# A change to a kernel

A Trainium2 kernel in raw Bass for eight cores. Each change is traced through the code before it is run; then its result is given, and at the end why.

## The inputs

From the reference program:

~~~python
kernel_name = 'mk_flamingo_gated_d4_seqx_r8_3bc8b9'
~~~

The reference program's inputs, by name, type and shape, before any split over the cores:

~~~text
x: float32 [16, 64, 512]
ctx_4096: float32 [16, 64, 512]
mask_1x1xSxS2_ff0: float32 [1, 1, 64, 64]
g_xattn: float32 [4]
g_ffn: float32 [4]
L0_xattn_Wq: float32 [512, 512]
L0_xattn_bq: float32 [512]
L0_xattn_Wk: float32 [512, 512]
L0_xattn_bk: float32 [512]
L0_xattn_Wv: float32 [512, 512]
L0_xattn_bv: float32 [512]
L0_ffn_router_w: float32 [8, 512]
L0_ffn_router_b: float32 [8]
L0_ffn_A: float32 [8, 16, 512]
L0_ffn_Bm: float32 [8, 512, 16]
L1_xattn_Wq: float32 [512, 512]
L1_xattn_Wk: float32 [512, 128]
L1_xattn_Wv: float32 [512, 128]
L1_xattn_Wo: float32 [512, 512]
L1_ffn_W: float32 [512, 512]
L1_ffn_bias: float32 [512]
L1_ffn_A: float32 [16, 16, 512]
L1_ffn_Bf: float32 [16, 512, 16]
L1_ffn_coeffs: float32 [16]
L1_ffn_scales: float32 [16]
L2_xattn_q_proj_w: float32 [4096, 512]
L2_xattn_k_proj_w: float32 [1024, 512]
L2_xattn_v_proj_w: float32 [1024, 512]
L2_xattn_o_proj_w: float32 [512, 4096]
L2_xattn_q_norm_w: float32 [128]
L2_xattn_k_norm_w: float32 [128]
L2_ffn_w_gate: float32 [1376, 512]
L2_ffn_w_up: float32 [1376, 512]
L2_ffn_w_down: float32 [512, 1376]
L3_xattn_Wq: float32 [1536, 512]
L3_xattn_Wk: float32 [384, 512]
L3_xattn_Wv: float32 [384, 512]
L3_xattn_Wo: float32 [512, 1536]
L3_ffn_w_gate_up: float32 [2752, 512]
L3_ffn_w_down: float32 [512, 1376]
~~~

## The kernel

This version passes the check below. Parts that the changes do not touch are left out, as marked.

~~~python
from contextlib import ExitStack
import numpy as np
import concourse.bass as bass
from concourse import mybir
F32 = mybir.dt.float32
F32R = mybir.dt.float32r
ALU = mybir.AluOpType
ACT = mybir.ActivationFunctionType
AX = mybir.AxisListType
CORES = 8
P = 128
B, S, D = 16, 64, 512
TOK = B * S
T = TOK // P
KC = D // P
HALF = TOK // 2
OWN_B = B // CORES
assert OWN_B * S == P and T == CORES
EPS = 1e-5
# ... lines 20 to 22 left out
E_BUFS = 3
F0_E, F0_R, F0_SCALING = 8, 16, 8.0 / 16
F0_N = F0_E + P
L1_KV, L1_REP, L1_HD = 8, 4, 16
F1_ER = 256
FF = 1376
FF_CUTS = [(0, 512), (512, 512), (1024, FF - 1024)]
FF_BLOCKS = -(-FF // P)
REP = 4
L2_KV, L2_HD = 8, 128
L3_KV, L3_HD = 4, 96
L3_KVD = L3_KV * L3_HD
PIECE = 2048
# ... lines 36 to 45 stand in the diff
    down = [(f"d{c}", 2, -(-n // P) * D) for c, (_, n) in enumerate(FF_CUTS)]
    return gate_up + down
FF_PIECES = ff_pieces()
# ... lines 49 to 56 left out
    for layer, groups in ((2, L2_KV), (3, L3_KV)):
# ... lines 58 to 60 left out
    at = queue.index(("ring", "l2q6"))
# ... lines 62 to 82 left out
def carve(region, sizes, at=0):
    parts = {}
    for name, shape in sizes.items():
        n = int(np.prod(shape))
        part = region[:, at:at + n]
        if len(shape) > 1:
            axes = "abcd"[:len(shape)]
            part = part.rearrange(f"p ({' '.join(axes)}) -> p {' '.join(axes)}", **dict(zip(axes, shape)))
        parts[name] = part
        at += n
    return parts, at
class Ring:
    def __init__(self, psum, banks, ready, drained):
        self.psum, self.banks, self.ready, self.drained = psum, banks, ready, drained
        self.at, self.n = {}, 0
    def fill(self, pe, key):
        n, depth = self.n, len(self.banks)
        self.at[key] = n
        self.n += 1
        if n >= depth:
            pe.wait_ge(self.drained[n % depth], n // depth)
        return self.psum[:, self.banks[n % depth], :]
    def filled(self, eng, key):
        n = self.at[key]
        eng.wait_ge(self.ready, n + 1)
        return self.psum[:, self.banks[n % len(self.banks)], :]
    def bank(self, key):
        return self.psum[:, self.banks[self.at[key] % len(self.banks)], :]
    def out(self, key):
        return self.drained[self.at[key] % len(self.banks)]
    def copied(self, eng, key):
        n, depth = self.at[key], len(self.banks)
        eng.wait_ge(self.drained[n % depth], n // depth + 1)
def build(nc, x_d, ctx_d, l0w_d, stream_d, f2_d, params_d, consts_d, out):
# ... lines 117 to 124 left out
    with ExitStack() as top:
        def sb(name, shape, dt=F32, scope=top):
            return scope.enter_context(nc.sbuf_tensor(name, shape, dt))
        def sem(name):
            return top.enter_context(nc.semaphore(name))
        psum = top.enter_context(nc.psum_tensor("psum", [P, 8, 512], F32))
        X = sb("X", [P, D])
        xn = sb("xn", [P, 2, D])
        xT = sb("xT", [P, KC, P])
        ctx_own = sb("ctx_own", [P, KC, P])
# ... lines 135 to 137 left out
        ln_stats = sb("ln_stats", [P, T, 6])
        ln_mv = sb("ln_mv", [P, T, 2])
# ... lines 140 to 145 stand in the diff
        er_w = sb("er_w", [P, 2])
        qk_norm = sb("qk_norm", [P, 1])
# ... lines 148 to 159 left out
        A_COLS, B_COLS = 20 * TOK, 17 * TOK + TOK // 2
        with ExitStack() as s:
            area_a = sb("area_a", [P, A_COLS], F32, s)
# ... lines 163 to 185 left out
        l2_k, l2_v, l2_vs, l2_kr, l2_sq, l2_kss, l2_kms, l2_rk = (m[n] for n in ("l2_k", "l2_v", "l2_vs", "l2_kr", "l2_sq", "l2_kss", "l2_kms", "l2_rk"))
        l1, a1 = carve(area_a, {"k": (2, P), "vt": (P,), "v": (OWN_B, 4, 2 * L1_HD), "q": (L1_REP, P), "d": (4, 2 * L1_REP, S),
                                "pt": (4, L1_REP, P), "o": (L1_REP, P), "gb": (D,),
                                "mx": (4, 8), "sm": (4, 8), "rs": (4, 8)}, a0)
        f0, _ = carve(area_a, {"h": (P,), "logit": (F0_E,), "p": (F0_E,), "m": (1,), "beats": (F0_E, F0_E), "ties": (F0_E, F0_E),
# ... lines 191 to 194 left out
        f1, a1f = carve(area_a, {"at": (2, D)}, a1)
# ... lines 196 to 198 left out
        l2, a5 = carve(area_a, {"q": (L2_KV, REP, P), "qs": (TURN_LAG + 1, REP, L2_HD), "d": (2, REP, S), "pt": (2, 2, P), "o": (2, REP, P), "sq": (REP, L2_HD),
                                "ss": (L2_KV, REP), "rms": (L2_KV, REP), "rq": (L2_KV, REP), "mx": (2, REP), "sm": (2, REP), "rs": (2, REP)}, a0)
# ... lines 201 to 210 stand in the diff
        def const(name):
            at, n = CONST[name]
            return consts[:, at:at + n]
        def param(name):
            at, n = PARAM[name]
            return params[:, at:at + n]
        ident_in, consts_in, params_in, more_params_in, own_in = (sem(n) for n in ("ident_in", "consts_in", "params_in", "more_params_in", "own_in"))
        x_in = [sem(f"x_in{i}") for i in range(2)]
        ctx_in_sem = [sem(f"ctx_in{i}") for i in range(2 * KC)]
        wk_in_sem = [sem(f"wk_in{i}") for i in range(KC)]
        wq_in_sem = [sem(f"wq_in{i}") for i in range(2)]
        ring_in = [sem(f"ring_in{i}") for i in range(SLOTS)]
# ... lines 223 to 228 stand in the diff
        l0_below_ready, l0_f_ready, l0_part_ready, l0_fs_ready, l0_p_ready = (sem(f"l0_{n}") for n in ("below_ready", "f_ready", "part_ready", "fs_ready", "p_ready"))
        pool_chain = sem("pool_chain")
        f0_shifted, f0_exp, f0_hw_ready = sem("f0_shifted"), sem("f0_exp"), sem("f0_hw_ready")
        v_zeroed, zeroed, zeros_read = sem("v_zeroed"), sem("zeroed"), sem("zeros_read")
        l2_k_meaned, l2_rk_ready, l2_ks_ready, qk_ready = (sem(n) for n in ("l2_k_meaned", "l2_rk_ready", "l2_ks_ready", "qk_ready"))
# ... lines 234 to 240 stand in the diff
        dve_chain = sem("dve_chain")
        stored = sem("stored")
        gemm = Ring(psum, (0, 1), sem("gemm_ready"), [sem(f"gemm_drained{i}") for i in range(2)])
        turn = Ring(psum, (4, 5), sem("turn_ready"), [sem(f"turn_drained{i}") for i in range(2)])
        quad = Ring(psum, (2, 3, 6, 7), sem("quad_ready"), [sem(f"quad_drained{i}") for i in range(4)])
# ... lines 246 to 261 left out
        def _(pe):
            ident, ones, swap, pair = (const(n) for n in ("ident", "ones", "swap", "pair"))
            def product(dst, terms, first=True, last=True):
                for n, (lhs, rhs) in enumerate(terms):
                    mm = nc.tensor.matmul(dst, lhs, rhs, start=first and n == 0, stop=last and n == len(terms) - 1)
                return mm
# ... lines 268 to 275 left out
            def keep_warm(dst, n):
                for _ in range(n):
                    mm = nc.tensor.matmul(dst, ident, consts[:, 0:D], start=True, stop=True)
                return mm
            def turn_x(i):
                for half in range(2):
                    dst = turn.fill(pe, ("ln", i, half))
                    if half == 0 and LN_WARM[i]:
                        keep_warm(dst, LN_WARM[i])
                    pe.wait_ge(xn_ready, T + 2 * (i - 1) + half + 1)
                    for kc in range(2):
                        at = (2 * half + kc) * P
                        mm = nc.tensor.transpose(dst[:, kc * P:(kc + 1) * P], xn[:, 0, at:at + P], ident)
                    mm.then_inc(turn.ready, 1)
            def turned(i):
                for half in range(2):
                    turn.copied(pe, ("ln", i, half))
# ... lines 293 to 411 left out
            def l2_rows(ring_, m, half, chunks=range(KC)):
                w = weights(f"l2{m}{half}")
                key = ("l2" + m, half)
                dst = ring_.fill(pe, key) if chunks[0] == 0 else ring_.bank(key)
                mm = product(dst, [(ctx_own[:, kc, :], w[:, kc * D:(kc + 1) * D]) for kc in chunks], chunks[0] == 0, chunks[-1] == KC - 1)
                if chunks[-1] == KC - 1:
                    mm.then_inc(ring_.ready, 1)
                    read_by(f"l2{m}{half}", ring_)
# ... lines 420 to 440 left out
            for i in range(4):
# ... lines 442 to 469 stand in the diff
            for r in range(L1_REP):
# ... lines 471 to 476 stand in the diff
                for kc in range(KC):
                    mm = nc.tensor.transpose(dst[:, kc * P:(kc + 1) * P], w[:, kc * F1_ER + c * P:kc * F1_ER + (c + 1) * P], ident)
                mm.then_inc(gemm.ready, 1)
            def f1_merge(kc, parts=range(3)):
                ab, w = weights("f1ab"), weights("f1w")
                for c in range(2):
                    gemm.copied(pe, ("f1at", c))
                key = ("f1w", kc)
                dst = quad.fill(pe, key) if parts[0] == 0 else quad.bank(key)
                terms = [(f1["at"][:, c, kc * P:(kc + 1) * P], ab[:, KC * F1_ER + c * D:KC * F1_ER + (c + 1) * D]) for c in range(2)]
                terms.append((ident, w[:, kc * D:(kc + 1) * D]))
                mm = product(dst, [terms[i] for i in parts], parts[0] == 0, parts[-1] == 2)
                if parts[-1] == 2:
                    mm.then_inc(quad.ready, 1)
# ... lines 491 to 516 left out
            f1_merge(2, range(0, 1))
            l1_turn(2)
            l1_turn(3)
            f1_merge(2, range(1, 2))
            dst = gemm.fill(pe, "l1o")
            gemm.copied(pe, "l1vs")
            for g in range(4):
                turn.copied(pe, ("l1t", g))
                for b in range(OWN_B):
                    tok = slice(b * S, (b + 1) * S)
                    mm = nc.tensor.matmul(dst[32 * g:32 * g + 32, :].rearrange("p (r n) -> p r n", r=L1_REP)[:, :, tok], l1["v"][:, b, g, :],
# ... lines 528 to 531 left out
            dst = gemm.fill(pe, "l1y")
# ... lines 533 to 548 stand in the diff
                product(dst[:, 0:n_q], [(xT[:, kc, :], w[:, kc * n_q:(kc + 1) * n_q]) for kc in range(KC)]).then_inc(quad.ready, 1)
# ... lines 550 to 554 left out
                    mm = nc.tensor.transpose(dst[0:hd, h * P:(h + 1) * P], a["qs"][:, j % a["qs"].shape[1], h, :], ident)
# ... lines 556 to 601 left out
            def l2_attention():
# ... lines 603 to 619 left out
                outputs(2, l2, L2_KV - 2, L2_HD, L2_KV, l2_o_read, range(0, 2))
                l2_values(L2_KV - 1)
# ... lines 622 to 627 stand in the diff
            l2_attention()
            def feed_forward(layer):
                split = layer == 2
# ... lines 631 to 636 left out
                def done(name, ring_):
                    if not split:
                        read_by(f"f3{name}", ring_)
                def gate_up(c):
# ... lines 641 to 649 stand in the diff
                        done(f"{m}{c}", quad)
# ... lines 651 to 659 left out
                def down(c):
# ... lines 661 to 665 left out
                    last = c == len(FF_CUTS) - 1
# ... lines 667 to 678 left out
                down(0)
# ... lines 680 to 690 stand in the diff
                for j in range(L3_KV):
                    mm = nc.tensor.transpose(dst[0:L3_HD, j * P:(j + 1) * P], l3["kt"][:, s, j * L3_HD:(j + 1) * L3_HD], ident)
# ... lines 693 to 705 left out
            def l3_values(j):
# ... lines 707 to 711 left out
                for b in range(OWN_B):
                    tok = slice(b * S, (b + 1) * S)
                    mm = nc.tensor.matmul(dst[0:L3_HD, :, tok], l3["v"][:, b, j * L3_HD:(j + 1) * L3_HD], l3["pt"][:, j % 2, :, tok], start=True, stop=True)
# ... lines 715 to 725 stand in the diff
            group_queries(3, 0, REP * L3_HD)
            l3_turn_keys(1)
# ... lines 728 to 735 stand in the diff
            l3_scores(0)
# ... lines 737 to 805 left out
        def _(pool):
# ... lines 807 to 811 left out
            def root(i, at, n=1):
                pool.wait_ge(var_ready, i + 1)
                nc.gpsimd.tensor_tensor(ln_rstd[:, at:at + n], ln_ve[:, at:at + n], minus_half[:, 0:n], ALU.pow).then_inc(rstd_ready, 1)
# ... lines 815 to 822 left out
            def link(ins):
                nonlocal adds
                adds += 1
                ins.then_inc(pool_chain, 1)
                pool.wait_ge(pool_chain, adds)
# ... lines 828 to 843 left out
            nc.gpsimd.memset(l1["v"], 0.0).then_inc(v_zeroed, 1)
            l0_total(2)
            def l2_key_norm(half):
                (gemm, quad)[half].copied(pool, ("l2k", half))
                nc.gpsimd.tensor_scalar(l2_kms[:, half, :], l2_kss[:, half, :], 1.0 / L2_HD, EPS, ALU.mult, ALU.add).then_inc(l2_k_meaned, 1)
                pool.wait_ge(l2_k_meaned, half + 1)
                nc.gpsimd.tensor_tensor(l2_rk[:, half, :], l2_kms[:, half, :], minus_half[:, :], ALU.pow).then_inc(l2_rk_ready, 1)
# ... lines 851 to 873 stand in the diff
            def copy(dst, src, function=ACT.Copy, **kw):
                return nc.scalar.activation(dst, src, function, **kw)
            def evacuate(ring_, key, dst, src, function=ACT.Copy, **kw):
                copy(dst, src, function, **kw).then_inc(ring_.out(key), 1)
            def by_chunk(ap):
                return ap.rearrange("p (k n) -> p k n", n=P)
            def ln_half(i, half):
                return by_chunk(turn.filled(act, ("ln", i, half))[:, 0:D // 2])
# ... lines 882 to 982 left out
            def l2_keys(half):
                key = ("l2k", half)
                ring_ = (gemm, quad)[half]
                src = ring_.filled(act, key)
                if half:
                    gemm.copied(act, ("l2k", 0))
                for j in range(4):
                    copy(l2_sq[:, j, :], src[:, j * L2_HD:(j + 1) * L2_HD], ACT.Square, accum_out=l2_kss[:, half, j:j + 1])
                evacuate(ring_, key, l2_kr[:, half, :], src)
            def l2_rows(ring_, key, dst, half):
                evacuate(ring_, key, dst[:, 4 * half:4 * half + 4, :].rearrange("p j d -> p (j d)"), ring_.filled(act, key))
# ... lines 994 to 996 left out
            def turned(i):
                for half in range(2):
                    evacuate(turn, ("ln", i, half), xT[:, 2 * half:2 * half + 2, :], ln_half(i, half))
            def l1_values():
                act.wait_ge(v_zeroed, 1)
                src = gemm.filled(act, "l1vs")
                gemm.copied(act, "l1kv")
                for b in range(OWN_B):
                    for i in range(2):
                        part = slice(i * S, (i + 1) * S)
                        rows = (l1["vt"] if i == b else src[:, 0:P])[part, :].rearrange("p (g i d) -> p g i d", g=4, i=2)[:, :, i, :]
                        ins = copy(l1["v"][part, b, :, i * L1_HD:(i + 1) * L1_HD], rows)
                ins.then_inc(gemm.out("l1vs"), 1)
# ... lines 1010 to 1026 stand in the diff
                evacuate(gemm, ("f1at", c), f1["at"][:, c, :], gemm.filled(act, ("f1at", c)), scale=er_w[:, c:c + 1])
            def f1_merged(kc):
                evacuate(quad, ("f1w", kc), f1["w"][:, kc, :], quad.filled(act, ("f1w", kc)))
# ... lines 1030 to 1036 stand in the diff
            f1_turned(1)
            l1_exps(0)
# ... lines 1039 to 1052 left out
            def f2_ternary(i):
                _, _, at, n, _ = f2_at[FF_PIECES[i][0]]
                act.wait_ge(rounded, i + 1)
                copy(f2_t[:, at:at + n], f2_w[:, at:at + n], bias=-MAGIC).then_inc(f2_ready, 1)
# ... lines 1057 to 1074 left out
            def l2_squares(j):
# ... lines 1076 to 1078 left out
                for h in range(REP):
                    ins = copy(l2["sq"][:, h, :], src[:, h * L2_HD:(h + 1) * L2_HD], ACT.Square, accum_out=l2["ss"][:, j, h:h + 1])
# ... lines 1081 to 1085 left out
            def l2_attention():
                for i in range(L2_KV + L2_LAG + 2):
# ... lines 1088 to 1092 left out
                        turned_queries(2, l2, i - TURN_LAG, L2_HD)
                    if L2_LAG + 1 <= i <= L2_KV + L2_LAG:
# ... lines 1095 to 1108 stand in the diff
                return [(P, at // P, whole)] + ([(n % P, at // P + whole, 1)] if n % P else [])
            def feed_forward(layer):
                by_act, other, function = ("u", "g", ACT.Copy) if layer == 2 else ("g", "u", ACT.Silu)
                def half_product(c):
                    n = FF_CUTS[c][1]
                    key = (by_act, layer, c)
# ... lines 1115 to 1121 stand in the diff
                    for rows, at, n in blocks(c):
                        first = (at - FF_CUTS[c][0] // P) * P
                        ins = copy(dst[0:rows, at:at + n, :], src[0:rows, first:first + n * P].rearrange("p (a n) -> p a n", a=n))
                    ins.then_inc(f2_h_hi if layer == 2 else turn.out(("h", layer, c)), 1)
                half_product(0)
                half_product(1)
                hidden(0)
# ... lines 1129 to 1159 stand in the diff
            l3_rows(1)
            turned_queries(3, l3, 1, L3_HD)
# ... lines 1162 to 1179 left out
        def _(dve):
            V = nc.vector
            steps = 0
            def mark(ins):
                nonlocal steps
                steps += 1
                ins.then_inc(dve_chain, 1)
            def settle():
                dve.wait_ge(dve_chain, steps)
            def link(ins):
                mark(ins)
                settle()
            def stats(x, t=0):
                link(V.bn_stats(ln_stats[:, t, :], x))
                link(V.bn_aggr(ln_mv[:, t, :], ln_stats[:, t, :]))
                return V.tensor_scalar(ln_ve[:, t:t + 1], ln_mv[:, t, 1:2], EPS, None, ALU.add)
            def inverse(i):
# ... lines 1197 to 1212 stand in the diff
                    toks = slice(half * HALF, (half + 1) * HALF)
                    dve.wait_ge(ctx_hi_done, 2 * kc + half + 1)
                    V.tensor_tensor(ctx_lo[:, kc, toks], ctx_in[:, kc, toks], ctx_hi[:, kc, toks], ALU.subtract).then_inc(ctx_ready, 1)
            def l0_stats(t):
                if t % 4 == 0:
                    dve.wait_ge(x_in[t // 4], (2 - t // 4) * 16)
                ins = stats(tile_rows(t), t)
                if t % 2:
                    ins.then_inc(var_ready, 1)
# ... lines 1222 to 1301 left out
            V.tensor_tensor(l0_fs[:, :, :], l0_f[:, :, :], l0_part[:, :, :], ALU.mult).then_inc(l0_fs_ready, 1)
            e = l0_own[:, 0:4 * (HT - 1), :].rearrange("p (g r) q -> p g r q", r=4)
            mark(V.tensor_tensor(e, e, l0_f[:, :, :].unsqueeze(2).to_broadcast([P, HT - 1, 4, S]), ALU.mult))
            V.tensor_reduce(out=l0_red[:, :], in_=quad.filled(dve, "l0sum").rearrange("p (n q) -> p q n", n=8), axis=AX.X, op=ALU.add).then_inc(quad.out("l0sum"), 1)
            quad.copied(dve, "l0sum")
            link(V.reciprocal(l0_rs[:, :], l0_red[:, :]))
            dve.wait_ge(l0_exp, PAIRS - 2 + 4)
# ... lines 1309 to 1319 stand in the diff
            dve.wait_ge(f0_exp, 1)
# ... lines 1321 to 1327 left out
            link(V.tensor_reduce(out=f0["rank"], in_=f0["beats"], axis=AX.X, op=ALU.add))
# ... lines 1329 to 1339 stand in the diff
                V.tensor_tensor(d, src, mx.unsqueeze(2).to_broadcast([P, n, keys]), ALU.subtract).then_inc(ring_.out(key), 1)
            def softmax_back(d, sm, rs, n, keys, ready):
                link(V.tensor_reduce(out=sm, in_=d, axis=AX.X, op=ALU.add))
                link(V.reciprocal(rs, sm))
                V.tensor_tensor(d, d, rs.unsqueeze(2).to_broadcast([P, n, keys]), ALU.mult).then_inc(ready, 1)
# ... lines 1345 to 1347 left out
            def l1_back(g):
                dve.wait_ge(l1_exp, g + 1)
                if g < 3:
                    link(V.tensor_reduce(out=l1["sm"][:, g, :], in_=l1["d"][:, g, :, :], axis=AX.X, op=ALU.add))
                    V.reciprocal(l1["rs"][:, g, :], l1["sm"][:, g, :]).then_inc(l1_rs_ready, 1)
# ... lines 1353 to 1359 left out
            l1_front(3)
# ... lines 1361 to 1372 stand in the diff
            def f2_scales():
                V.tensor_scalar(w_scale[:, :], turn.filled(dve, "abs")[:, 0:3], 1.0 / (FF * D), None, ALU.mult).then_inc(turn.out("abs"), 1)
# ... lines 1375 to 1380 left out
            def f2_round(i):
                _, m, at, n, _ = f2_at[FF_PIECES[i][0]]
                w = f2_w[:, at:at + n]
                link(V.tensor_scalar(w, w, w_inv[:, m:m + 1], MAGIC, ALU.mult, ALU.add))
                V.tensor_scalar(w, w, MAGIC - 1.0, MAGIC + 1.0, ALU.max, ALU.min).then_inc(rounded, 1)
            def l2_queries(j):
# ... lines 1387 to 1393 stand in the diff
                src = quad.filled(dve, key)[:, 0:REP * S].rearrange("p (h k) -> p h k", h=REP)
                V.tensor_tensor(d, src, param("mask").unsqueeze(1).to_broadcast([P, REP, S]), ALU.add).then_inc(quad.out(key), 1)
                quad.copied(dve, key)
                link(V.tensor_reduce(out=mx, in_=d, axis=AX.X, op=ALU.max))
                V.tensor_tensor(d, d, mx.unsqueeze(2).to_broadcast([P, REP, S]), ALU.subtract).then_inc(l2_shifted, 1)
# ... lines 1399 to 1401 left out
            def l2_attention():
                for i in range(L2_KV + L2_LAG):
# ... lines 1404 to 1407 left out
                    if i == 0:
# ... lines 1409 to 1418 stand in the diff
                V.tensor_copy(l3["qs"][:, j % 2, :, :], src).then_inc(quad.out(key), 1)
# ... lines 1420 to 1424 left out
            def feed_forward(layer):
                by_act, other = ("u", "g") if layer == 2 else ("g", "u")
                def hidden(c):
# ... lines 1428 to 1434 stand in the diff
                    key = ("h", layer, c)
                    src = turn.filled(dve, key)
                    dve.wait_ge(f2_h_hi, c + 1)
                    for i in range(-(-n // P)):
                        rows, blk = min(P, n - i * P), at // P + i
                        ins = V.tensor_tensor(ff["lo"][0:rows, blk, :], src[0:rows, i * P:(i + 1) * P], ff["hi"][0:rows, blk, :], ALU.subtract)
                    ins.then_inc(turn.out(key), 1)
# ... lines 1442 to 1446 left out
                if layer == 2:
# ... lines 1448 to 1454 stand in the diff
                src = turn.filled(dve, key)[:, 0:D // 2].rearrange("p (k n) -> p k n", n=P)
# ... lines 1456 to 1462 stand in the diff
            l3_queries(2)
# ... lines 1464 to 1468 left out
            l3_front(2)
# ... lines 1470 to 1476 stand in the diff
def cols(m):
# ... lines 1478 to 1485 left out
    for c, (at, n) in enumerate(FF_CUTS):
# ... lines 1487 to 1530 left out
        at, n = PARAM[name]
# ... lines 1532 to 1538 left out
        at, n = CONST[name]
        consts[:, at:at + n] = a
    maps = []
    for core in range(CORES):
# ... lines 1543 to 1552 left out
    ins = [nc.dram_tensor(n, a.shape, mybir.dt.from_np(a.dtype), kind="ExternalInput").ap() for n, a in maps[0].items()]
# ... lines 1554 to 1557 left out
~~~

## The check

Each version is built for the chip and then run in the instruction-level simulator with its race detector on. The run must end, and the outputs must be finite and agree with the reference within bounds. A version can fail by a data race, a semaphore race, a deadlock, NaN or inf, wrong values, a read of memory that it has not written, or a refusal by the build. The simulator fills memory that was never written with NaN and refuses most reads of bytes that still belong to an earlier tile.

## Change 1, to the kernel above

~~~diff
--- before.py
+++ after.py
@@ -36,10 +36,9 @@
 RING, RING_MORE = 4, 2
 SLOTS = RING + RING_MORE
 START_WARM = 4
-LN_WARM = {1: 0, 2: 0, 3: 0, 4: 0, 5: 0, 6: 0, 7: 4}
+LN_WARM = {1: 0, 2: 0, 3: 0, 4: 0, 5: 0, 6: 0, 7: 1}
 L2_LAG = 5
 TURN_LAG = 2
-F2_WARM = 1
 MAGIC = 1.5 * 2.0 ** 23
 def ff_pieces():
     gate_up = [(f"{m}{c}", i, KC * n) for c, (_, n) in enumerate(FF_CUTS) for i, m in enumerate("gu")]
@@ -140,6 +139,8 @@
         ln_ve = sb("ln_ve", [P, T])
         ln_rstd = sb("ln_rstd", [P, T])
         minus_half = sb("minus_half", [P, REP])
+        ln_sum = sb("ln_sum", [P, T])
+        ln_by = sb("ln_by", [P, T])
         warm = sb("warm", [P, 16])
         tanh_g = sb("tanh_g", [P, 8])
         gate = sb("gate", [P, 4])
@@ -201,10 +202,10 @@
         ff, a2 = carve(area_a, {"e": (2, D), "h": (3, D), "t": (FF_BLOCKS, P)}, a0)
         m, a3 = carve(area_ar, {"hi": (FF_BLOCKS, P), "lo": (FF_BLOCKS, P), "x_hi": (KC, P), "x_lo": (KC, P)}, a2)
         ff.update(m)
-        l3, a4 = carve(area_a, {"k": (L3_KV, OWN_B, 2, S), "v": (OWN_B, L3_KVD), "xs": (KC, P),
+        l3, a4 = carve(area_a, {"k": (L3_KV, OWN_B, 2, S), "v": (OWN_B, L3_KVD),
                                 "qs": (2, REP, L3_HD), "q": (L3_KV, REP, P), "d": (2, REP, P), "pt": (2, REP, P), "o": (2, REP, P),
                                 "mx": (2, REP), "sm": (2, REP), "rs": (2, REP)}, a0)
-        m, a9 = carve(area_a, {"kt": (2, L3_KVD)}, 14 * TOK)
+        m, a9 = carve(area_a, {"kt": (2, L3_KVD), "cs": (KC, P)}, 14 * TOK)
         l3.update(m)
         assert max(a3, a4, a5) <= 14 * TOK and a9 <= 16 * TOK
         f2_w, f2_t = area_b, area_br
@@ -223,6 +224,7 @@
         f2_in = [sem(f"f2_in{i}") for i in range(len(FF_PIECES))]
         wk_hi_done, wq_hi_done, ctx_hi_done = sem("wk_hi_done"), sem("wq_hi_done"), sem("ctx_hi_done")
         wk_ready, wq_ready, ctx_ready = sem("wk_ready"), sem("wq_ready"), sem("ctx_ready")
+        ln_by_ready = sem("ln_by_ready")
         exponent_ready, var_ready, rstd_ready, xn_ready, x_hi_done = (sem(n) for n in ("exponent_ready", "var_ready", "rstd_ready", "xn_ready", "x_hi_done"))
         tanh_ready, er_ready = sem("tanh_ready"), sem("er_ready")
         l0_first_ready, l0_m_ready, mx_ready, l0_exp, l0_added, l0_own_ready = (sem(n) for n in ("l0_first_ready", "l0_m_ready", "mx_ready", "l0_exp", "l0_added", "l0_own_ready"))
@@ -234,7 +236,7 @@
         l1_exp, l1_rs_ready, l1_p_ready, l1_p_last = (sem(n) for n in ("l1_exp", "l1_rs_ready", "l1_p_ready", "l1_p_last"))
         l2_vs_in, f1_gb_ready = sem("l2_vs_in"), sem("f1_gb_ready")
         l2_squared, l2_meaned, l2_rq_ready, l2_shifted, l2_exp, l2_p_ready, l2_o_read = (sem(f"l2_{n}") for n in ("squared", "meaned", "rq_ready", "shifted", "exp", "p_ready", "o_read"))
-        l3_xs_ready, l3_exp, l3_p_ready, l3_o_read = (sem(f"l3_{n}") for n in ("xs_ready", "exp", "p_ready", "o_read"))
+        l3_cs_ready, l3_exp, l3_p_ready, l3_o_read = (sem(f"l3_{n}") for n in ("cs_ready", "exp", "p_ready", "o_read"))
         abs_ready, abs_row_ready, w_scaled = sem("abs_ready"), sem("abs_row_ready"), sem("w_scaled")
         rounded, f2_ready = sem("rounded"), sem("f2_ready")
         f2_x_hi, f2_h_hi, ff_d_read = sem("f2_x_hi"), sem("f2_h_hi"), sem("ff_d_read")
@@ -442,28 +444,30 @@
                 y = dst.rearrange("p (d h) -> p h d", h=L0_H)[:, 4 * i:4 * i + 4, :]
                 mm = nc.tensor.transpose(y, l0_out[:, i * P:(i + 1) * P], ident)
             mm.then_inc(turn.ready, 1)
-            l2_rows(gemm, "k", 0, range(1, KC))
+            l2_rows(gemm, "k", 0, range(1, 2))
             dst = gemm.fill(pe, "l1vs")
             gemm.copied(pe, "l1kv")
             nc.tensor.matmul(dst[:, 0:P], swap, l1["vt"], start=True, stop=True).then_inc(gemm.ready, 1)
-            l2_rows(quad, "k", 1, range(0, 1))
             turn_x(1)
+            l2_rows(gemm, "k", 0, range(2, 3))
             w = weights("f0")
-            dst = gemm.fill(pe, "f0h")
+            dst = quad.fill(pe, "f0h")
             turned(1)
-            product(dst[:, 0:F0_N], [(xT[:, kc, :], w[:, kc * F0_N:(kc + 1) * F0_N]) for kc in range(KC)]).then_inc(gemm.ready, 1)
-            l2_rows(quad, "k", 1, range(1, KC))
-            l2_rows(quad, "v", 0, range(0, 1))
+            product(dst[:, 0:F0_N], [(xT[:, kc, :], w[:, kc * F0_N:(kc + 1) * F0_N]) for kc in range(KC)]).then_inc(quad.ready, 1)
+            l2_rows(gemm, "k", 0, range(3, KC))
+            l2_rows(quad, "k", 1, range(0, 3))
             dst = turn.fill(pe, "f0t")
             pe.wait_ge(f0_hw_ready, 1)
             nc.tensor.transpose(dst[:, 0:P], f0["hw"], ident).then_inc(turn.ready, 1)
+            l2_rows(quad, "k", 1, range(3, KC))
             w = weights("f0")
             dst = gemm.fill(pe, "f0y")
             turn.copied(pe, "f0t")
             nc.tensor.matmul(dst, f0["t"], w[:, KC * F0_N:KC * F0_N + D], start=True, stop=True).then_inc(gemm.ready, 1)
             read_by("f0", gemm)
-            l2_rows(quad, "v", 0, range(1, KC))
+            l2_rows(quad, "v", 0, range(0, 2))
             turn_x(2)
+            l2_rows(quad, "v", 0, range(2, 3))
             w = weights("l1q")
             dst = gemm.fill(pe, "l1q")
             turned(2)
@@ -471,6 +475,7 @@
                 mm = product(dst[:, r * P:(r + 1) * P], [(w[:, kc * D + r * P:kc * D + (r + 1) * P], xT[:, kc, :]) for kc in range(KC)])
             mm.then_inc(gemm.ready, 1)
             read_by("l1q", gemm)
+            l2_rows(quad, "v", 0, range(3, KC))
             def f1_turn(c):
                 w = weights("f1ab")
                 dst = gemm.fill(pe, ("f1at", c))
@@ -533,16 +538,18 @@
             gemm.copied(pe, "l1o")
             product(dst, [(l1["o"][:, r, :], w[:, r * D:(r + 1) * D]) for r in range(L1_REP)]).then_inc(gemm.ready, 1)
             read_by("l1o", gemm)
-            f1_merge(3)
+            f1_merge(3, range(0, 2))
+            turn_x(3)
+            f1_merge(3, range(2, 3))
             read_by("f1ab", quad)
             read_by("f1w", quad)
-            turn_x(3)
             dst = gemm.fill(pe, "f1y")
             turned(3)
             for kc in range(KC):
                 quad.copied(pe, ("f1w", kc))
-            product(dst, [(xT[:, kc, :], f1["w"][:, kc, :]) for kc in range(KC)]).then_inc(gemm.ready, 1)
-            l2_rows(gemm, "v", 1)
+                mm = product(dst, [(xT[:, kc, :], f1["w"][:, kc, :])], kc == 0, kc == KC - 1)
+            mm.then_inc(gemm.ready, 1)
+            l2_rows(gemm, "v", 1, range(0, 2))
             def group_queries(layer, j, n_q):
                 w = weights(f"l{layer}q{j}")
                 dst = quad.fill(pe, ("q", layer, j))
@@ -622,6 +629,7 @@
                 outputs(2, l2, L2_KV - 2, L2_HD, L2_KV, l2_o_read, range(2, REP))
                 outputs(2, l2, L2_KV - 1, L2_HD, L2_KV, l2_o_read)
             turn_x(4)
+            l2_rows(gemm, "v", 1, range(2, KC))
             l2_turn_keys(0)
             l2_turn_keys(1)
             turned(4)
@@ -641,9 +649,6 @@
                     n = FF_CUTS[c][1]
                     for m in "gu":
                         dst = quad.fill(pe, (m, layer, c))
-                        if split and m == "g" and c == 0:
-                            keep_warm(dst, F2_WARM)
-                            turned(5)
                         w = matrix(f"{m}{c}")
                         xs = (ff["x_hi"], ff["x_lo"]) if split else (xT,)
                         product(dst[:, 0:n], [(x[:, kc, :], w[:, kc * n:(kc + 1) * n]) for kc in range(KC) for x in xs]).then_inc(quad.ready, 1)
@@ -680,11 +685,14 @@
                 turn_h(2)
                 down(1)
                 down(2)
-            def l3_product(m, s, x):
-                dst = quad.fill(pe, ("l3" + m, s))
+            def l3_product(m, s, x, chunks=range(KC)):
+                key, first, last = ("l3" + m, s), chunks[0] == 0, chunks[-1] == KC - 1
+                dst = quad.fill(pe, key) if first else quad.bank(key)
                 w2 = [weights(f"l3kv{i}") for i in range(2)]
                 at = "kv".index(m)
-                product(dst[:, 0:L3_KVD], [(x[:, kc, :], w2[kc // 2][:, (kc % 2 * 2 + at) * L3_KVD:(kc % 2 * 2 + at + 1) * L3_KVD]) for kc in range(KC)]).then_inc(quad.ready, 1)
+                mm = product(dst[:, 0:L3_KVD], [(x[:, kc, :], w2[kc // 2][:, (kc % 2 * 2 + at) * L3_KVD:(kc % 2 * 2 + at + 1) * L3_KVD]) for kc in chunks], first, last)
+                if last:
+                    mm.then_inc(quad.ready, 1)
             def l3_turn_keys(s):
                 dst = turn.fill(pe, ("l3kt", s))
                 quad.copied(pe, ("l3k", s))
@@ -715,11 +723,15 @@
                 mm.then_inc(quad.ready, 1)
             def l3_outputs(j, heads=range(REP)):
                 outputs(3, l3, j, L3_HD, L3_KV, l3_o_read, heads)
-            l3_product("k", 0, ctx_own)
+            l3_product("k", 0, ctx_own, range(0, 2))
             turn_x(5)
+            l3_product("k", 0, ctx_own, range(2, KC))
+            turned(5)
             feed_forward(2)
-            l3_product("v", 0, ctx_own)
+            pe.wait_ge(l3_cs_ready, 2)
+            l3_product("v", 0, l3["cs"], range(0, 2))
             turn_x(6)
+            l3_product("v", 0, l3["cs"], range(2, KC))
             l3_turn_keys(0)
             turned(6)
             l3_product("k", 1, xT)
@@ -728,8 +740,7 @@
             group_queries(3, 1, REP * L3_HD)
             turn_queries(3, l3, 0, L3_HD)
             group_queries(3, 2, REP * L3_HD)
-            pe.wait_ge(l3_xs_ready, 2)
-            l3_product("v", 1, l3["xs"])
+            l3_product("v", 1, xT)
             for i in range(2):
                 read_by(f"l3kv{i}", quad)
             turn_queries(3, l3, 1, L3_HD)
@@ -851,23 +862,40 @@
                 pool.wait_ge(l2_rk_ready, half + 1)
                 k = l2_kr[:, half, :].rearrange("p (j d) -> p j d", j=4)
                 nc.gpsimd.tensor_tensor(k, k, l2_rk[:, half, :].unsqueeze(2).to_broadcast([P, 4, L2_HD]), ALU.mult).then_inc(l2_ks_ready, 1)
-            root(T // 2, 0)
+            def root_by(i, factor, other=1.0):
+                at = slice(i, i + 1)
+                pool.wait_ge(rstd_ready, T // 2 + i)
+                nc.gpsimd.tensor_scalar(ln_by[:, at], ln_rstd[:, at], factor, other, ALU.mult, ALU.mult).then_inc(ln_by_ready, 1)
+            root(T // 2, 1)
             l2_key_norm(0)
             l2_key_norm(1)
-            root(T // 2 + 1, 0)
+            root(T // 2 + 1, 2)
+            root_by(2, L1_HD ** -0.5)
             for g in range(3):
                 d, rs = l1["d"][:, g, :, :], l1["rs"][:, g, :]
                 pool.wait_ge(l1_rs_ready, g + 1)
                 nc.gpsimd.tensor_tensor(d, d, rs.unsqueeze(2).to_broadcast([P, 8, S]), ALU.mult).then_inc(l1_p_ready, 1)
-            root(T // 2 + 2, 0)
-            root(T // 2 + 3, 0)
+            root(T // 2 + 2, 3)
+            pool.wait_ge(tanh_ready, 1)
+            root_by(3, tanh_g[:, 5:6])
+            pool.wait_ge(abs_ready, len(FF_PIECES))
+            pool.wait_ge(own_in, 16)
+            for half in range(2):
+                here, there = slice(half * S, (half + 1) * S), slice((1 - half) * S, (2 - half) * S)
+                nc.gpsimd.tensor_copy(l3["cs"][:, :, here], ctx_own[:, :, there]).then_inc(l3_cs_ready, 1)
+            root(T // 2 + 3, 4)
+            root_by(4, ln_rstd[:, 4:5], 1.0 / L2_HD)
+            pool.wait_ge(ln_by_ready, 3)
             for j in range(L2_KV):
                 pool.wait_ge(l2_squared, j + 1)
-                nc.gpsimd.tensor_scalar(l2["rms"][:, j, :], l2["ss"][:, j, :], 1.0 / L2_HD, EPS, ALU.mult, ALU.add).then_inc(l2_meaned, 1)
+                nc.gpsimd.tensor_scalar(l2["rms"][:, j, :], l2["ss"][:, j, :], ln_by[:, 4:5], EPS, ALU.mult, ALU.add).then_inc(l2_meaned, 1)
                 pool.wait_ge(l2_meaned, j + 1)
                 nc.gpsimd.tensor_tensor(l2["rq"][:, j, :], l2["rms"][:, j, :], minus_half[:, :], ALU.pow).then_inc(l2_rq_ready, 1)
-            for i in range(4, 7):
-                root(T // 2 + i, 0)
+            root(T // 2 + 4, 5)
+            root_by(5, ln_rstd[:, 5:6])
+            root(T // 2 + 5, 6)
+            root_by(6, L3_HD ** -0.5)
+            root(T // 2 + 6, 7)
         @block.scalar
         def _(act):
             loads = 0
@@ -1010,17 +1038,17 @@
             for b in range(2):
                 src = quad.filled(act, ("l0o", b))[:, 0:4 * S].rearrange("p (i q) -> p i q", i=4)
                 evacuate(quad, ("l0o", b), l0_out.rearrange("p (i b q) -> p i b q", i=4, b=2)[:, :, b, :], src)
-            l2_keys(0)
             turned(1)
-            l1_values()
             act.wait_ge(f0_shifted, 1)
             copy(f0["p"], f0["p"], ACT.Exp).then_inc(f0_exp, 1)
+            l2_keys(0)
+            l1_values()
+            evacuate(turn, "f0t", f0["t"], turn.filled(act, "f0t")[:, 0:P])
             l2_keys(1)
-            evacuate(turn, "f0t", f0["t"], turn.filled(act, "f0t")[:, 0:P])
-            l2_rows(quad, ("l2v", 0), l2_v, 0)
             turned(2)
             f2_abs("l1q")
             evacuate(gemm, "l1q", l1["q"].rearrange("p r n -> p (r n)"), gemm.filled(act, "l1q"))
+            l2_rows(quad, ("l2v", 0), l2_v, 0)
             def f1_turned(c):
                 if c == 0:
                     act.wait_ge(er_ready, 1)
@@ -1030,7 +1058,8 @@
             def l1_exps(g):
                 quad.copied(act, ("l1s", g))
                 d = l1["d"][:, g, :, :]
-                copy(d, d, ACT.Exp, scale=L1_HD ** -0.5).then_inc(l1_exp, 1)
+                act.wait_ge(ln_by_ready, 1)
+                copy(d, d, ACT.Exp, scale=ln_by[:, 2:3]).then_inc(l1_exp, 1)
             def l1_turned(g):
                 evacuate(turn, ("l1t", g), l1["pt"][:, g, :, :].rearrange("p r n -> p (r n)"), turn.filled(act, ("l1t", g)))
             f1_turned(0)
@@ -1095,14 +1124,15 @@
                         turned_weights(2, l2, i - L2_LAG - 1)
                     if L2_LAG <= i < L2_KV + L2_LAG:
                         l2_exps(i - L2_LAG)
-                    if 1 <= i <= L2_LAG:
+                    if 1 <= i <= L2_LAG - 1:
                         f2_ternary(i - 1)
-                    if L2_KV < i <= L2_KV + 4:
-                        f2_ternary(L2_LAG + i - L2_KV - 1)
+                    if L2_KV < i <= L2_KV + 5:
+                        f2_ternary(L2_LAG + i - L2_KV - 2)
             def l3_exps(j):
                 d = l3["d"][:, j % 2, :, :]
                 quad.copied(act, ("s", 3, j))
-                copy(d, d, ACT.Exp, scale=L3_HD ** -0.5).then_inc(l3_exp, 1)
+                act.wait_ge(ln_by_ready, 5)
+                copy(d, d, ACT.Exp, scale=ln_by[:, 6:7]).then_inc(l3_exp, 1)
             def blocks(c):
                 at, n = FF_CUTS[c]
                 whole = n // P
@@ -1115,7 +1145,11 @@
                     src = quad.filled(act, key)
                     if c >= 2:
                         quad.copied(act, (other, layer, c - 2))
-                    evacuate(quad, key, ff["e"][:, c % 2, 0:n], src[:, 0:n], function)
+                    scale = {}
+                    if layer == 3:
+                        act.wait_ge(rstd_ready, T // 2 + 7)
+                        scale = {"scale": ln_rstd[:, 7:8]}
+                    evacuate(quad, key, ff["e"][:, c % 2, 0:n], src[:, 0:n], function, **scale)
                 def hidden(c):
                     src = turn.filled(act, ("h", layer, c))
                     dst = ff["hi"] if layer == 2 else ff["t"]
@@ -1129,31 +1163,29 @@
                 half_product(2)
                 hidden(1)
                 hidden(2)
+            def l3_scale(s, rows=slice(0, P)):
+                if s == 0:
+                    return {}
+                act.wait_ge(rstd_ready, T // 2 + 6)
+                return {"scale": ln_rstd[rows, 6:7]}
             def l3_keys(s):
-                evacuate(quad, ("l3k", s), l3["kt"][:, s, :], quad.filled(act, ("l3k", s))[:, 0:L3_KVD])
+                evacuate(quad, ("l3k", s), l3["kt"][:, s, :], quad.filled(act, ("l3k", s))[:, 0:L3_KVD], **l3_scale(s))
             def l3_rows(s):
                 src = quad.filled(act, ("l3v", s))
-                copy(l3["v"][0:S, s, :], src[0:S, 0:L3_KVD])
-                evacuate(quad, ("l3v", s), l3["v"][S:P, 1 - s, :], src[S:P, 0:L3_KVD])
+                copy(l3["v"][0:S, 1 - s, :], src[0:S, 0:L3_KVD], **l3_scale(s, slice(0, S)))
+                evacuate(quad, ("l3v", s), l3["v"][S:P, s, :], src[S:P, 0:L3_KVD], **l3_scale(s, slice(S, P)))
             def l3_turned_keys(s):
                 src = turn.filled(act, ("l3kt", s))[0:L3_HD, :].rearrange("p (j b k) -> p j b k", j=L3_KV, b=2)
-                copy(l3["k"][0:L3_HD, :, 0, s, :], src[:, :, 0, :])
-                evacuate(turn, ("l3kt", s), l3["k"][0:L3_HD, :, 1, 1 - s, :], src[:, :, 1, :])
+                copy(l3["k"][0:L3_HD, :, 0, 1 - s, :], src[:, :, 0, :])
+                evacuate(turn, ("l3kt", s), l3["k"][0:L3_HD, :, 1, s, :], src[:, :, 1, :])
             l2_attention()
             l3_keys(0)
             for half in range(2):
                 copy(ff["x_hi"][:, 2 * half:2 * half + 2, :], ln_half(5, half)).then_inc(f2_x_hi, 1)
             feed_forward(2)
+            turned(6)
+            l3_turned_keys(0)
             l3_rows(0)
-            for half in range(2):
-                src, chunks = ln_half(6, half), slice(2 * half, 2 * half + 2)
-                evacuate(turn, ("ln", 6, half), xT[:, chunks, :], src)
-            l3_turned_keys(0)
-            for half in range(2):
-                src, chunks = xT[:, 2 * half:2 * half + 2, :], slice(2 * half, 2 * half + 2)
-                turn.copied(act, ("ln", 6, half))
-                copy(l3["xs"][:, chunks, 0:S], src[:, :, S:P])
-                copy(l3["xs"][:, chunks, S:P], src[:, :, 0:S]).then_inc(l3_xs_ready, 1)
             l3_keys(1)
             l3_turned_keys(1)
             turned_queries(3, l3, 0, L3_HD)
@@ -1197,16 +1229,17 @@
                 dve.wait_ge(rstd_ready, i + 1)
             def normalise(x, slot, t=0):
                 V.tensor_scalar(xn[:, slot, :], x, ln_mv[:, t, 0:1], ln_rstd[:, t:t + 1], ALU.subtract, ALU.mult).then_inc(xn_ready, 1)
+            def add_to_x(ring_, key, g, i=None):
+                src = ring_.filled(dve, key)
+                total = {} if i is None else {"accum_out": ln_sum[:, i:i + 1]}
+                V.scalar_tensor_tensor(out=X[:, :], in0=src, scalar=g, in1=X[:, :], op0=ALU.mult, op1=ALU.add, **total).then_inc(ring_.out(key), 1)
+                ring_.copied(dve, key)
             def layer_norm(i):
-                stats(X[:, :]).then_inc(var_ready, 1)
-                inverse(T // 2 + i - 1)
                 for half in range(2):
                     cols = slice(half * D // 2, (half + 1) * D // 2)
-                    V.tensor_scalar(xn[:, 0, cols], X[:, cols], ln_mv[:, 0, 0:1], ln_rstd[:, 0:1], ALU.subtract, ALU.mult).then_inc(xn_ready, 1)
-            def add_to_x(ring_, key, g):
-                src = ring_.filled(dve, key)
-                V.scalar_tensor_tensor(out=X[:, :], in0=src, scalar=g, in1=X[:, :], op0=ALU.mult, op1=ALU.add).then_inc(ring_.out(key), 1)
-                ring_.copied(dve, key)
+                    V.scalar_tensor_tensor(out=xn[:, 0, cols], in0=ln_sum[:, i:i + 1].to_broadcast([P, D // 2]), scalar=-1.0 / D, in1=X[:, cols],
+                                           op0=ALU.mult, op1=ALU.add).then_inc(xn_ready, 1)
+                stats(X[:, :], i).then_inc(var_ready, 1)
             V.memset(xn[:, 0, :], 0.0).then_inc(zeroed, 1)
             for kc in range(KC):
                 for half in range(2):
@@ -1309,11 +1342,12 @@
             last = (PAIRS - 2) % E_BUFS
             for h, n, e in ((0, 8, l0_own[:, 0:8, :]), (8, 4, l0_own[:, 8:12, :]), (12, 4, l0_e[:, last:last + 2, :, 0, :].rearrange("p b r q -> p (b r) q"))):
                 V.tensor_tensor(l0_own[:, h:h + n, :], e, l0_rs[:, :].unsqueeze(1).to_broadcast([P, n, S]), ALU.mult).then_inc(l0_p_ready, 1)
-            add_to_x(turn, "l0y", tanh_g[:, 0:1])
+            add_to_x(turn, "l0y", tanh_g[:, 0:1], 1)
             layer_norm(1)
-            src = gemm.filled(dve, "f0h")
-            mark(V.tensor_tensor(f0["logit"], src[:, 0:F0_E], param("router_b"), ALU.add))
-            V.tensor_copy(f0["h"], src[:, F0_E:F0_N]).then_inc(gemm.out("f0h"), 1)
+            src = quad.filled(dve, "f0h")
+            inverse(T // 2)
+            mark(V.scalar_tensor_tensor(out=f0["logit"], in0=src[:, 0:F0_E], scalar=ln_rstd[:, 1:2], in1=param("router_b"), op0=ALU.mult, op1=ALU.add))
+            V.tensor_copy(f0["h"], src[:, F0_E:F0_N]).then_inc(quad.out("f0h"), 1)
             settle()
             link(V.tensor_reduce(out=f0["m"], in_=f0["logit"], axis=AX.X, op=ALU.max))
             V.tensor_scalar(f0["p"], f0["logit"], f0["m"], None, ALU.subtract).then_inc(f0_shifted, 1)
@@ -1329,11 +1363,11 @@
             link(V.scalar_tensor_tensor(out=f0["w"], in0=f0["rank"], scalar=1.5, in1=f0["p"], op0=ALU.is_lt, op1=ALU.mult))
             link(V.tensor_reduce(out=f0["m"], in_=f0["w"], axis=AX.X, op=ALU.add))
             link(V.reciprocal(f0["m"], f0["m"]))
-            link(V.tensor_scalar(f0["w"], f0["w"], f0["m"], None, ALU.mult))
-            gemm.copied(dve, "f0h")
+            link(V.tensor_scalar(f0["w"], f0["w"], f0["m"], ln_rstd[:, 1:2], ALU.mult, ALU.mult))
+            quad.copied(dve, "f0h")
             V.tensor_tensor(f0["hw"].rearrange("p (e r) -> p e r", e=F0_E), f0["h"].rearrange("p (e r) -> p e r", e=F0_E),
                             f0["w"].unsqueeze(2).to_broadcast([P, F0_E, F0_R]), ALU.mult).then_inc(f0_hw_ready, 1)
-            add_to_x(gemm, "f0y", gate[:, 0:1])
+            add_to_x(gemm, "f0y", gate[:, 0:1], 2)
             layer_norm(2)
             def softmax_front(ring_, key, src, d, mx, n, keys):
                 link(V.tensor_reduce(out=mx, in_=src, axis=AX.X, op=ALU.max))
@@ -1361,12 +1395,13 @@
             l1_back(2)
             l1_back(3)
             V.tensor_scalar(l1["gb"], param("f1_bias"), tanh_g[:, 5:6], None, ALU.mult).then_inc(f1_gb_ready, 1)
-            add_to_x(gemm, "l1y", tanh_g[:, 1:2])
+            add_to_x(gemm, "l1y", tanh_g[:, 1:2], 3)
             layer_norm(3)
             dve.wait_ge(f1_gb_ready, 1)
             dve.wait_ge(xn_ready, T + 6)
             link(V.tensor_tensor(X[:, :], X[:, :], l1["gb"], ALU.add))
-            add_to_x(gemm, "f1y", tanh_g[:, 5:6])
+            dve.wait_ge(ln_by_ready, 2)
+            add_to_x(gemm, "f1y", ln_by[:, 3:4], 4)
             layer_norm(4)
             dve.wait_ge(abs_ready, len(FF_PIECES))
             V.tensor_reduce(out=abs_row[:, :], in_=abs_part[:, :, :], axis=AX.X, op=ALU.add).then_inc(abs_row_ready, 1)
@@ -1387,7 +1422,8 @@
                 key = ("q", 2, j)
                 src = quad.filled(dve, key).rearrange("p (h d) -> p h d", h=REP)
                 dve.wait_ge(l2_rq_ready, j + 1)
-                V.tensor_tensor(l2["qs"][:, j % (TURN_LAG + 1), :, :], src, l2["rq"][:, j, :].unsqueeze(2).to_broadcast([P, REP, L2_HD]), ALU.mult).then_inc(quad.out(key), 1)
+                V.scalar_tensor_tensor(out=l2["qs"][:, j % (TURN_LAG + 1), :, :], in0=src, scalar=ln_rstd[:, 4:5],
+                                       in1=l2["rq"][:, j, :].unsqueeze(2).to_broadcast([P, REP, L2_HD]), op0=ALU.mult, op1=ALU.mult).then_inc(quad.out(key), 1)
             def l2_front(j):
                 key = ("s", 2, j)
                 d, mx = l2["d"][:, j % 2, :, :], l2["mx"][:, j % 2, :]
@@ -1409,10 +1445,10 @@
                         f2_scales()
                     if i >= L2_LAG:
                         back(l2, i - L2_LAG, S, l2_exp, l2_p_ready)
-                    if i < L2_LAG:
+                    if i < L2_LAG - 1:
                         f2_round(i)
-                    if L2_KV <= i < L2_KV + 4:
-                        f2_round(L2_LAG + i - L2_KV)
+                    if L2_KV <= i < L2_KV + 5:
+                        f2_round(L2_LAG + i - L2_KV - 1)
             def l3_queries(j):
                 key = ("q", 3, j)
                 src = quad.filled(dve, key)[:, 0:REP * L3_HD].rearrange("p (h d) -> p h d", h=REP)
@@ -1428,7 +1464,12 @@
                     n = FF_CUTS[c][1]
                     key = (other, layer, c)
                     quad.copied(dve, (by_act, layer, c))
-                    ins = V.tensor_tensor(ff["h"][:, c, 0:n], quad.filled(dve, key)[:, 0:n], ff["e"][:, c % 2, 0:n], ALU.mult)
+                    u = quad.filled(dve, key)[:, 0:n]
+                    if layer == 2:
+                        ins = V.tensor_tensor(ff["h"][:, c, 0:n], u, ff["e"][:, c % 2, 0:n], ALU.mult)
+                    else:
+                        inverse(T // 2 + 6)
+                        ins = V.scalar_tensor_tensor(out=ff["h"][:, c, 0:n], in0=u, scalar=ln_rstd[:, 7:8], in1=ff["e"][:, c % 2, 0:n], op0=ALU.mult, op1=ALU.mult)
                     ins.then_inc(quad.out(key), 1)
                 def low(c):
                     at, n = FF_CUTS[c]
@@ -1448,7 +1489,7 @@
                     low(1)
                     low(2)
             l2_attention()
-            add_to_x(gemm, "l2y", tanh_g[:, 2:3])
+            add_to_x(gemm, "l2y", tanh_g[:, 2:3], 5)
             layer_norm(5)
             for half in range(2):
                 key, chunks = ("ln", 5, half), slice(2 * half, 2 * half + 2)
@@ -1456,7 +1497,9 @@
                 dve.wait_ge(f2_x_hi, half + 1)
                 V.tensor_tensor(ff["x_lo"][:, chunks, :], src, ff["x_hi"][:, chunks, :], ALU.subtract).then_inc(turn.out(key), 1)
             feed_forward(2)
-            add_to_x(gemm, ("fy", 2), gate[:, 3:4])
+            dve.wait_ge(ln_by_ready, 4)
+            link(V.tensor_tensor(gate[:, 3:4], gate[:, 3:4], ln_by[:, 5:6], ALU.mult))
+            add_to_x(gemm, ("fy", 2), gate[:, 3:4], 6)
             layer_norm(6)
             l3_queries(0)
             l3_queries(1)
@@ -1470,7 +1513,7 @@
             l3_back(2)
             l3_front(3)
             l3_back(3)
-            add_to_x(gemm, "l3y", tanh_g[:, 3:4])
+            add_to_x(gemm, "l3y", tanh_g[:, 3:4], 7)
             layer_norm(7)
             feed_forward(3)
             add_to_x(gemm, ("fy", 3), tanh_g[:, 7:8])
~~~

### Trace

1. The diff, in order.
 - `LN_WARM[7]` 4→1, `F2_WARM` removed.
 - New `ln_sum`, `ln_by` [P, 8], and sem `ln_by_ready`.
 - `l3` loses `xs`; `cs` (KC, P) is carved at 14*TOK behind `kt`; `l3_xs_ready` becomes `l3_cs_ready`.
 - PE: `l2k0` is cut into chunks 1, 2 and 3 around `l1vs`, `turn_x(1)` and `f0h`. `f0h` moves from gemm to quad. `l2k1`, `l2v0`, `l2v1`, `f1_merge(3)`, `l3k0` and `l3v0` are split.
 - Pool: `root` targets columns 1..7; `root_by` and the `cs` copies are new.
 - Act: reordered; scales come from `ln_by` and `ln_rstd`; the l3 halves swap.
 - DVE: `layer_norm` only subtracts the mean; `add_to_x` sums through `accum_out`; the reciprocal deviation is applied later.

2. Reciprocal counts. Layer 0 leaves `var_ready` at 4, and layer norm i raises it to 4+i. `root(4, 1)` waits 5 and `root(10, 7)` waits 11. `rstd_ready` follows the same numbers: `root_by(2)` waits 6, `root_by(6)` waits 10, and layer 3's `half_product` waits `T // 2 + 7` = 11. These meet their producers.

3. `ln_by_ready`: `root_by` 2, 3, 4, 5, 6 give values 1 to 5. `l1_exps` waits 1, `f1y` waits 2, the Pool's RMS loop waits 3, the gate multiply waits 4, `l3_exps` waits 5. Each waits for the column it reads.

4. Arithmetic. `f0` logits are rstd times product plus bias, and `f0["w"]` takes another rstd for `h`. The layer 2 mean square is multiplied by rstd²/128 before EPS, and queries by rstd. Feed-forward 2 is bilinear, so `gate[:, 3:4]` takes rstd². L1 and L3 exponent scales carry rstd once. Nothing here changes a finite result beyond rounding.

5. `layer_norm` reads `ln_sum[:, i:i + 1]` directly after `add_to_x`. Is the accumulator visible? `ring_.copied(dve, key)` waits for the increment on that same instruction. `stats` reads X only after that wait too. This closes.

6. Space: `kt` is 2*384 = 768 and `cs` 512, so a9 = 14336 + 1280 = 15616, below 16384. Who used those bytes earlier is in left-out lines; the copies wait for `abs_ready` at its full count and for `own_in`. The printed lines show no conflict.

7. `cs` content: each half of the tokens is exchanged, written by two Pool copies, and PE waits `l3_cs_ready` 2 before reading it. With the product on `cs`, row half 0 holds batch 1, matching `l3["v"][0:S, 1 - s]` at s=0; product `v` 1 uses `xT` directly and goes to slot 0. The keys are not swapped before their product: `l3_product("k", 0, ctx_own)` evacuates to `l3["k"][:, :, 0, 1 - s, :]` for batch 0, so context keys sit in slot 1 and latent keys in slot 0 there. The values agree: batch 0 has latent rows 0:S in slot 0 and context from `cs` on partitions S:P in slot 0. The transposed-weight row order is consistent with keys slot 0 then slot 1 only when `v[0:S, b]` matches slot 0: for b=0, `v[0:S, 0]` comes from s=1 (latent) and `v[S:P, 0]` from s=0 (context). This closes.

8. Now the split gemm group. `Ring.fill` assigns `self.at[key] = n`, and `filled` does `eng.wait_ge(self.ready, n + 1)`. The scheme requires ready increments to come in fill order. Call the gemm index of `l2k0` k. Its chunk 0 was filled earlier, since `l2_rows(gemm, "k", 0, range(1, 2))` takes `ring_.bank(key)`. `l1vs` is filled after it; before the change, chunks 1..3 finished first.

9. Question: which matmul now raises gemm.ready to k+1? PE order after the change:
 - `l2_rows(gemm, "k", 0, range(1, 2))`: `chunks[-1] == KC - 1` is false, no increment.
 - `dst = gemm.fill(pe, "l1vs")`, index k+1, then `...stop=True).then_inc(gemm.ready, 1)`. ready becomes k+1.
 - `turn_x(1)`, chunk 2, `f0h` on quad with its own `quad.ready` increment.
 - `l2_rows(gemm, "k", 0, range(3, KC))`: the last matmul into the bank of `l2k0`; ready becomes k+2.
 So `l1vs` satisfies the wait meant for `l2k0`.

10. Reader: Act runs `turned(1)`, `act.wait_ge(f0_shifted, 1)`, the exponent, then `l2_keys(0)`. There `src = ring_.filled(act, key)` waits gemm.ready >= k+1, which `l1vs` already met. It then reads `src` with `ACT.Square` four times and evacuates it.

11. Does another wait order the read behind chunk 3? The nearest is `f0_shifted`: DVE raises it after `quad.filled(dve, "f0h")`, whose increment is on the `f0h` product. That product precedes chunk 3 in PE order. `turned(1)` rests on the transposes of `turn_x(1)`, also earlier. `inverse(T // 2)` rests on Pool and DVE only. `if half:` skips the gemm wait for half 0. No edge leads from the chunk 3 matmul to Act.

12. Consequence: PE write and ScalarE read of one whole bank are unordered. The Trainium skill's PSUM page says two engines on one bank and quadrant at once collide, and asks for a semaphore guard. In practice DVE's reduction, the Pool power and the exponent may take longer than one matmul, so the values might come out right, but nothing orders them. All gemm.ready increments are from PE in order, and matmuls complete in program order, so this is no semaphore race in itself.

13. Could it instead hang? `l1_values` waits gemm.ready >= k+2, which chunk 3 supplies, and chunk 3 waits for nothing of Act's `l2_keys(0)`. `f0y` waits for `l2k0` drained, later. No cycle.

14. The other splits: `l2k1` and `l2v0` start after `f0h` has incremented quad, with no quad fill inside their gaps. `l2v1` spans only `turn_x(4)`; `l3k0` and `l3v0` span `turn_x`; `f1_merge(3)` spans `turn_x(3)`. Their ready order equals fill order. Only `l2k0` has a same-ring fill inside it.

15. Weighing: deadlock and NaN sources close, and the arithmetic holds. The `l2k0` read in `l2_keys(0)` lacks an ordering edge on every schedule, whatever the timing. A race detector is expected to report PE's chunk 3 write against Act's read.

Verdict before the run: it fails with a data race (chance of passing: 5 in 100).

### Result

The version failed with a data race.

~~~text
PsumBankConflict: PSUM bank conflict (core 0): Activation READ(psum) and the earlier PE WRITE(psum) both use PSUM bank 1, partitions 0-31, and nothing orders them: the earlier instruction is PE instruction #552 and engine Activation is only synchronized with PE instructions through #551.
Prior Instruction I-775 :  PE Matmult wait:S[ring_in2]>=16 out=[dt.float32@psum_set+512:[[4096, 128], [1, 512]]] in=[dt.float32@ring_set+5632:[[8192, 128], [1, 512]], dt.float32@ctx_own_set+384:[[512, 128], [1, 128]]] start_tensor_calc=False stop_tensor_calc=True tile_size=(128, 128) tile_position=(0, 0)  update:S[gemm_ready]++1
Current Instruction I-2198 : ACT Activation wait:S[gemm_ready]>=16 out=[dt.float32@area_a_set+4096:[[20480, 128], [1, 128]], dt.float32@area_a_set+4608:[[20480, 128], [1, 1]]] in=[dt.float32@psum_set+512:[[4096, 128], [1, 128]], 0, 1, 0] func=ActivationFunctionType.Square 
~~~

## Trying a fix

Step 9 found this fault. The earlier side, PE instruction #552 (I-775, `stop_tensor_calc=True`, `ctx_own_set+384`), is chunk 3 of `l2k0` in bank 1; the current side, I-2198, is the first Square of `l2_keys(0)`, and its `gemm_ready` >= 16 is met by `l1vs`.

~~~diff
--- before.py
+++ after.py
@@ -446,7 +446,4 @@
             mm.then_inc(turn.ready, 1)
             l2_rows(gemm, "k", 0, range(1, 2))
-            dst = gemm.fill(pe, "l1vs")
-            gemm.copied(pe, "l1kv")
-            nc.tensor.matmul(dst[:, 0:P], swap, l1["vt"], start=True, stop=True).then_inc(gemm.ready, 1)
             turn_x(1)
             l2_rows(gemm, "k", 0, range(2, 3))
@@ -456,4 +453,7 @@
             product(dst[:, 0:F0_N], [(xT[:, kc, :], w[:, kc * F0_N:(kc + 1) * F0_N]) for kc in range(KC)]).then_inc(quad.ready, 1)
             l2_rows(gemm, "k", 0, range(3, KC))
+            dst = gemm.fill(pe, "l1vs")
+            gemm.copied(pe, "l1kv")
+            nc.tensor.matmul(dst[:, 0:P], swap, l1["vt"], start=True, stop=True).then_inc(gemm.ready, 1)
             l2_rows(quad, "k", 1, range(0, 3))
             dst = turn.fill(pe, "f0t")
~~~

With `l1vs` filled after chunk 3, the sixteenth `gemm_ready` increment is that of `l2k0`, and `l1_values` waits for the seventeenth. Ring indices and banks stay the same, and all the splits remain. Act reads `l1vs` only after `l2_keys(0)`, and the moved matmul waits for nothing later, so no cycle appears. The remaining risk is a second fault hidden behind the first, such as `cs` sharing bytes with an earlier buffer in left-out lines. Chance of passing: 85 in 100.

The patched version passed the check.

The run confirms that with `l1vs` filled behind chunk 3 the simulator's check passes; the patched version was not run on a chip. The patch cures the fault: `gemm_ready` counts in fill order again. All splits stay. It gives up the early place of `l1vs`, which now queues behind `turned(1)` and the `f0h` product. The risk named for `cs` in left-out lines did not show.

## Why change 1 failed

The rule comes from `Ring.fill` and `Ring.filled`: products are numbered as they are filled, and a reader waits `self.ready` for `n + 1`, so increments must come in fill order. Before the change, chunks 1 to 3 of `l2k0` were issued, with the increment on the last, before `l1vs` was filled.

A chip is exposed too: the Trainium skill's PSUM page says a ScalarE read and a TensorE write on one bank and quadrant at once collide, and a read ahead of chunk 3 takes a partial sum. Whether the overlap occurs in time was not run.

The trace in hindsight. The forecast before the first run was right; steps 8 to 11 decided it.

Step 4 misnames one operand: `l2["ss"]` is a sum of squares, and `ln_by[:, 4:5]`, rstd²/128, makes the scaled mean square of it; a mean square is not multiplied by it. The arithmetic is still right.

Step 7 says that product `v` 1 "goes to slot 0". That holds only for partitions 0:S. `l3_rows(1)` copies rows S:P to `l3["v"][S:P, 1, :]`, and this middle index is the batch, not a key slot. The placement still agrees with the keys for both batches: batch 0 has latent rows first and context rows second, and batch 1 has them the other way round, as `l3_turned_keys` places its keys.

Step 14's "`l2v1` spans only `turn_x(4)`" agrees with the printed lines: the text between `range(0, 2)` and `range(2, KC)` otherwise holds definitions such as `group_queries` and `l2_attention`, which issue nothing until they are called, and the printed call `l2_attention()` comes after both parts. That no gemm fill lies inside that gap still rests on partly left-out lines.

Step 6's earlier use of the `cs` bytes also rested on left-out lines. The patched version, which keeps that split and `cs`, settles both doubts for the simulator.

To carry over. When an accumulation on a ring with one shared ready count is split, check that no other key of that ring is filled and signalled between its first chunk and the increment on its last; otherwise the reader's count is met early.
